# A change to a kernel

A Trainium2 kernel in raw Bass. Each change is traced through the code before it is run; then its result is given, and at the end why.

## The inputs

The reference program's inputs, by name, type and shape:

~~~text
x: float32 [16, 256, 256]
ctx_1024: float32 [16, 256, 256]
L0_attn_w_qkv: float32 [256, 768]
L0_attn_w_out: float32 [256, 256]
L0_xattn_igate_kernel: float32 [768, 4]
L0_xattn_igate_bias: float32 [4]
L0_xattn_fgate_kernel: float32 [768, 4]
L0_xattn_fgate_bias: float32 [4]
L0_xattn_outnorm_scale: float32 [256]
L0_ffn_centroids: float32 [16, 256]
L0_ffn_expert_biases: float32 [16]
L0_ffn_Wr: float32 [16, 256, 256]
L0_ffn_br: float32 [16, 256]
L0_ffn_Ws: float32 [2, 256, 256]
L0_ffn_bs: float32 [2, 256]
~~~

## The kernel

This version passes the check below. Parts that the changes do not touch are left out, as marked.

~~~python
import concourse.bass as bass
from concourse import mybir
from contextlib import ExitStack
from collections import namedtuple
B, T, C = 16, 256, 256
NT = T // 128
CH = C // 128
NHA, DA = 16, C // 16
NP = NHA // 2
NHX, DX = 4, C // 4
NE, NS = 16, 2
WS = 64.0
NEG = -1e30
PB = 4
JOBS = 6
Seq = namedtuple("Seq", "n half par")
LAGS = 6
def decoder_layer(nc, x, ctx, w_qkv, w_out, igk, igb, fgk, fgb, onorm, centT, ebias, WrT, br, WsT, bs, rope_cos, rope_sin, out):
    f32, f16, bf16, u32 = mybir.dt.float32, mybir.dt.float16, mybir.dt.bfloat16, mybir.dt.uint32
    ALU, ACT, AX = mybir.AluOpType, mybir.ActivationFunctionType, mybir.AxisListType
    stack = ExitStack()
    with stack:
        def sb(name, shape, dt=f32):
            return stack.enter_context(nc.sbuf_tensor(name, shape, dt))
        def sem(name):
            return stack.enter_context(nc.semaphore(name))
        ident = sb("ident", [128, 128])
        ident16 = sb("ident16", [128, 128], f16)
# ... lines 29 to 50 left out
        cent_l = sb("cent_l", [128, CH, NE], f16)
        ebias_bc = sb("ebias_bc", [128, NE])
        ball = sb("ball", [NE + NS, C])
        estage = sb("estage", [128, 2, CH, C])
        ew_h = sb("ew_h", [128, CH, NE + 1, C], f16)
        ew_l = sb("ew_l", [128, CH, NE + 1, C], f16)
        xin = [sb(f"xin{i}", [128, NT, C]) for i in range(2)]
        p_stats = sb("p_stats", [128, NT, 6])
        p_mv = sb("p_mv", [128, NT, 2])
# ... lines 60 to 68 left out
        kst = sb("kst", [128, NT, NHA, 64], f16)
        qT = [sb(f"qT{i}", [128, NP, T], f16) for i in range(2)]
        kT = [sb(f"kT{i}", [128, NP, T], f16) for i in range(2)]
        v17 = [sb(f"v17_{i}", [128, NT, NHA, DA + 1]) for i in range(2)]
        xres = [sb(f"xres{i}", [128, NT, C]) for i in range(2)]
        qmT = sb("qmT", [128, NP, T], f16)
        probs = [sb(f"probs{j}", [128, 1024]) for j in range(PB)]
        rec = sb("rec", [128, NT, NHA])
        o_n = sb("o_n", [128, NT, C])
        oT_h = sb("oT_h", [128, NT, CH, 128], f16)
# ... lines 79 to 136 left out
        acc = sb("acc", [128, NT, 2, C])
        fin = [sb(f"fin{i}", [128, NT, C]) for i in range(2)]
        ring = [stack.enter_context(nc.psum_tensor(f"ring{i}", [128, 1024], f32)) for i in range(2)]
        proj = stack.enter_context(nc.psum_tensor("proj", [128, 512], f32))
        tp = stack.enter_context(nc.psum_tensor("tp", [128, 512], f32))
        obank = stack.enter_context(nc.psum_tensor("obank", [128, 512], f32))
        rbank = stack.enter_context(nc.psum_tensor("rbank", [128, 512], f32))
        tp16 = tp[:, :].bitcast(f16).rearrange("p (a q) -> p a q", a=NP)
        w_in, pool_ready, w_hi, w_lo, g_sum, zeros_in = map(sem, ("w_in", "pool_ready", "w_hi", "w_lo", "g_sum", "zeros_in"))
        misc_in, dve_held, pe_held, pool_held, dve_g, pool_g = map(sem, ("misc_in", "dve_held", "pe_held", "pool_held", "dve_g", "pool_g"))
        x_in, xres_in, ctx_in = ([sem(f"{n}{i}") for i in range(2)] for n in ("x_in", "xres_in", "ctx_in"))
        names = ("p_var p_rstd p_xn p_xT p_xh p_xl p_qk p_roped p_rot p_hi p_lo p_tr p_te p_vp p_vev dve_p pool_p "
                 "s_done m_done q_rt q_rte t_done e_done k_done av_done n_done o_t o_h o_l w_done x1_done dve_q "
                 "c_cp r_var r_rstd r_xn r_tr r_th r_tl r_g r_ga r_sc r_at r_ac r_mb r_e r_em r_qk r_c r_h r_hn "
                 "r_gv r_gr r_n x2_done dve_r act_r pool_r").split()
        (p_var, p_rstd, p_xn, p_xT, p_xh, p_xl, p_qk, p_roped, p_rot, p_hi, p_lo, p_tr, p_te, p_vp, p_vev, dve_p, pool_p,
         s_done, m_done, q_rt, q_rte, t_done, e_done, k_done, av_done, n_done, o_t, o_h, o_l, w_done, x1_done, dve_q,
         c_cp, r_var, r_rstd, r_xn, r_tr, r_th, r_tl, r_g, r_ga, r_sc, r_at, r_ac, r_mb, r_e, r_em, r_qk, r_c, r_h, r_hn,
         r_gv, r_gr, r_n, x2_done, dve_r, act_r, pool_r) = map(sem, names)
        e_in = [sem("e_in0"), sem("e_in1")]
        e_ws, e_hi, e_lo = map(sem, ("e_ws", "e_hi", "e_lo"))
        (f_var, f_rstd, f_u, f_xu, f_ut, f_uh, f_ul, f_rt, f_lg, f_sh, f_ex, f_g, f_gt, f_gte, f_base, f_quad, f_comb, f_fin,
         f_baseread, dve_f, pool_f) = map(sem, ("f_var f_rstd f_u f_xu f_ut f_uh f_ul f_rt f_lg f_sh f_ex f_g f_gt f_gte "
                                                "f_base f_quad f_comb f_fin f_baseread dve_f pool_f").split())
        out_sent = [sem("out_sent0"), sem("out_sent1")]
        def wait(eng, s, value):
            if not isinstance(value, int) or value > 0:
                eng.wait_ge(s, value)
        def held(eng, s):
            eng.sem_inc(s, 1)
        def pipeline(body, engine, lags=LAGS, peel=6):
            def step(i):
                return [Seq(i - d, (i - d) // 2, (i - d) % 2) if 0 <= i - d < B else None for d in range(lags)]
            for i in range(peel):
                body(step(i))
            with engine.Fori(peel // 2, B // 2) as it:
                for u in range(2):
                    body([Seq(it * 2 + (u - d), it + (u - d) // 2, (u - d) % 2) for d in range(lags)])
            for i in range(B, B + lags - 1):
                body(step(i))
        USES = {
# ... lines 178 to 192 left out
        def bank_free(pe, bank, name, seqs):
            uses = USES[bank]
            at = [u[0] for u in uses].index(name)
            now = next(s.n + d for d, s in enumerate(seqs) if s is not None)
            for back in range(1, len(uses) + 1):
                _, lag, s, per, count = uses[(at - back) % len(uses)]
                n = now - lag - int(at < back)
                if not isinstance(n, int) or 0 <= n < B:
                    wait(pe, s, n * per + count)
                    return
        block = stack.enter_context(nc.Block())
        x_v = x.rearrange("b (t p) c -> b p t c", p=128)
        ctx_v = ctx.rearrange("b (t p) c -> b p t c", p=128)
        out_v = out.rearrange("b (t p) c -> b p t c", p=128)
        EXPERTS = NE + NS
        @block.sync
        def _(sp):
            sp.dma_start(xin[0][:], x_v[0]).then_inc(x_in[0], 16)
            sp.dma_start(wstage[:], w_qkv.rearrange("(c p) n -> p c n", p=128)).then_inc(w_in, 16)
            sp.dma_start(cos_t[:], rope_cos).then_inc(w_in, 16)
            sp.dma_start(sin_t[:], rope_sin).then_inc(w_in, 16)
            sp.dma_start(wostage[:], w_out.rearrange("(c p) n -> p c n", p=128)).then_inc(w_in, 16)
            sp.dma_start(gstage[:, 0], igk.rearrange("(c p) n -> p c n", p=128)).then_inc(w_in, 16)
            sp.dma_start(gstage[:, 1], fgk.rearrange("(c p) n -> p c n", p=128)).then_inc(w_in, 16)
            sp.dma_start(cent32[:], centT.rearrange("(c p) n -> p c n", p=128)).then_inc(w_in, 16)
            sp.wait_ge(zeros_in, 1)
            sp.dma_start(gbias[0:NHX, :], igb.rearrange("(h a) -> h a", a=1)).then_inc(misc_in, 16)
            sp.dma_start(gbias[32:32 + NHX, :], fgb.rearrange("(h a) -> h a", a=1)).then_inc(misc_in, 16)
            sp.dma_start(onorm_bc[:], onorm.partition_broadcast(128)).then_inc(misc_in, 16)
            sp.dma_start(ebias_bc[:], ebias.partition_broadcast(128)).then_inc(misc_in, 16)
            sp.dma_start(ball[0:NE, :], br).then_inc(misc_in, 16)
            sp.dma_start(ball[NE:NE + NS, :], bs).then_inc(misc_in, 16)
            def expert(k):
                if k >= 2:
                    sp.wait_ge(e_lo, k - 1)
                src = WrT[:, k] if k < NE else WsT[:, k - NE]
                sp.dma_start(estage[:, k % 2], src.rearrange("(c p) o -> p c o", p=128)).then_inc(e_in[k % 2], 16)
            sent = [0]
            def body(seqs):
                b = seqs[7]
                if b:
                    sp.wait_ge(f_fin, 2 * b.n + 2)
                    sp.dma_start(out_v[b.n], fin[b.par][:]).then_inc(out_sent[b.par], 16)
                b = seqs[0]
                if b and not (isinstance(b.n, int) and b.n == 0):
                    wait(sp, p_xn, b.n - 1)
                    sp.dma_start(xin[b.par][:], x_v[b.n]).then_inc(x_in[b.par], 16)
                b = seqs[2]
                if b:
                    wait(sp, x1_done, 2 * (b.n - 1))
                    sp.dma_start(xres[b.par][:], x_v[b.n]).then_inc(xres_in[b.par], 16)
                b = seqs[3]
                if b:
                    wait(sp, r_tr, b.n - 1)
                    wait(sp, c_cp, b.n - 1)
                    sp.dma_start(ctx_t[b.par][:], ctx_v[b.n]).then_inc(ctx_in[b.par], 16)
                if seqs[0] and isinstance(seqs[0].n, int):
                    for _ in range(4):
                        if sent[0] < EXPERTS:
                            expert(sent[0])
                            sent[0] += 1
            pipeline(body, nc.sync, lags=8, peel=8)
            for i in range(2):
                sp.wait_ge(out_sent[i], 16 * (B // 2))
        @block.gpsimd
        def _(pool):
# ... lines 259 to 276 left out
            g.memset(kst[:], 0.0)
            for i in range(2):
                g.memset(qst[i][:], 0.0)
                g.memset(v17[i][:], 1.0)
                g.memset(ctx65[i][:], 1.0)
            g.iota(iota16[:], pattern=[[1, NE]], base=0, channel_multiplier=0,
                   allow_small_or_imprecise_dtypes=True).then_inc(zeros_in, 1)
            pool.wait_ge(zeros_in, 3)
            g.memset(kst[:, :, :, 3 * DA:3 * DA + 1], 1.0)
            g.tensor_copy(ident16[:], ident[:])
# ... lines 287 to 296 left out
            def p_rstd_step(b):
                rstd(p_rs[:], p_ve[:], p_mv[:, :, 1], NT, 1e-5, p_var, b.n + 1,
                     lambda i: link(i, pool_p, b, 1, "p"), p_rstd)
# ... lines 300 to 302 left out
            def mask_probs(b, j):
                pool.wait_ge(e_done, JOBS * b.n + j + 1)
                held(pool, pool_held)
                if j < 2:
                    view = probs[j % PB][:, :].rearrange("p (a q) -> p a q", q=128)
                    pattern = [[0, 8], [1, 128]]
                else:
                    view = probs[j % PB][:, :].rearrange("p (a k q) -> p a k q", k=2, q=128)[:, :, 1, :]
                    pattern = [[0, 4], [1, 128]]
                g.affine_select(out=view, in_=view, compare_op=ALU.is_ge, fill=0.0, base=0, pattern=pattern,
                                channel_multiplier=-1).then_inc(k_done, 1)
            def ctx_copy(b):
                pool.wait_ge(ctx_in[b.par], 16 * (b.half + 1))
                wait(pool, r_h, 2 * (b.n - 1))
                held(pool, pool_held)
                for t in range(NT):
                    last = g.tensor_copy(ctx65[b.par][:, t, :, 0:DX], ctx_t[b.par][:, t].rearrange("p (h d) -> p h d", h=NHX))
                last.then_inc(c_cp, 1)
# ... lines 321 to 340 left out
            def f_sum(b):
                pool.wait_ge(f_u, b.n + 1)
                wait(pool, f_fin, 2 * (b.n - 1))
                g.tensor_tensor(xu[b.par][:], u_t[:], x2[:], ALU.add).then_inc(f_xu, 1)
            split = [0]
            def split_expert(k):
                if k == NE:
                    return split_shared()
                pool.wait_ge(e_in[k % 2], 16 * (k // 2 + 1))
                w, hi, lo = estage[:, k % 2], ew_h[:, :, k], ew_l[:, :, k]
                g.tensor_scalar(w, w, WS, None, ALU.mult).then_inc(e_ws, 1)
                pool.wait_ge(e_ws, k + 1)
                g.tensor_copy(hi, w).then_inc(e_hi, 1)
                pool.wait_ge(e_hi, k + 1)
                g.tensor_tensor(lo, w, hi, ALU.subtract).then_inc(e_lo, 1)
            def split_shared():
                for i in range(2):
                    pool.wait_ge(e_in[i], 16 * (NE // 2 + 1))
                w, hi, lo = estage[:, 0], ew_h[:, :, NE], ew_l[:, :, NE]
                g.tensor_tensor(w, w, estage[:, 1], ALU.add).then_inc(e_ws, 1)
                pool.wait_ge(e_ws, NE + 1)
                g.tensor_scalar(w, w, WS, None, ALU.mult).then_inc(e_ws, 1)
                pool.wait_ge(e_ws, NE + 2)
                g.tensor_copy(hi, w).then_inc(e_hi, 1)
                pool.wait_ge(e_hi, NE + 1)
                g.tensor_tensor(lo, w, hi, ALU.subtract).then_inc(e_lo, 1)
            def some_experts(count):
                for _ in range(count):
                    if split[0] <= NE:
                        split_expert(split[0])
                        split[0] += 1
            pool.wait_ge(misc_in, 96)
            def body(seqs):
                l0, l1, l2, l3, l4, l5 = seqs
                if l0: p_rstd_step(l0)
                if l3: r_rstd_step(l3)
                if l2: mask_probs(l2, 5)
                if l3: ctx_copy(l3)
                if l4: h_rstd_step(l4)
                if l1: mask_probs(l1, 0)
                if l4: finish_r(l4)
                if l1: mask_probs(l1, 1)
                if l4: f_rstd_step(l4)
                if l3: mask_E(l3)
                if l1: mask_probs(l1, 2)
                if l4: f_sum(l4)
                if l1: mask_probs(l1, 3)
                if l1: mask_probs(l1, 4)
                if l0 and isinstance(l0.n, int): some_experts(4)
            pipeline(body, nc.gpsimd)
        @block.scalar
        def _(act):
# ... lines 393 to 403 left out
            a.activation(wo_h[:], wostage[:], ACT.Copy, scale=WS)
            a.activation(gw_h[:], gsum[:], ACT.Copy, scale=WS)
            a.activation(cent_h[:], cent32[:], ACT.Copy, scale=WS).then_inc(w_hi, 1)
            def xT_hi(b):
                act.wait_ge(p_xT, b.n + 1)
                wait(act, p_vp, 2 * b.n)
                a.activation(xT_h[:].rearrange("p c q -> p (c q)"), tp[:], ACT.Copy).then_inc(p_xh, 1)
            def high_parts(b, t):
                act.wait_ge(p_rot, 2 * b.n + t + 1)
                wait(act, q_rt, 2 * (b.n - 2) + t + 1)
                wait(act, p_tr, 4 * (b.n - 1) + 2 * t + 2)
                q_to = qst[b.par][:, t].rearrange("p h (a s) -> p h a s", a=2)[:, :, :, 0:DA]
                k_to = kst[:, t, :, 0:2 * DA].rearrange("p h (a s) -> p h a s", a=2)
                a.activation(q_to, rot[:, 0].unsqueeze(2).broadcast_to([128, NHA, 2, DA]), ACT.Copy)
                a.activation(k_to, rot[:, 1].unsqueeze(2).broadcast_to([128, NHA, 2, DA]), ACT.Copy).then_inc(p_hi, 1)
            def transposed(b, n):
                t, is_k = divmod(n, 2)
                act.wait_ge(p_tr, 4 * b.n + n + 1)
                wait(act, t_done if is_k else s_done, JOBS * (b.n - 1))
                dst = (kT if is_k else qT)[b.par]
                a.activation(dst[:, :, bass.ts(t, 128)], tp16, ACT.Copy).then_inc(p_te, 1)
            def v_out(b, t):
                act.wait_ge(p_vp, 2 * b.n + t + 1)
                wait(act, av_done, JOBS * (b.n - 1))
                a.activation(v17[b.par][:, t, :, 0:DA], proj[:, 0:C].rearrange("p (h d) -> p h d", h=NHA), ACT.Copy,
                             scale=1.0 / WS).then_inc(p_vev, 1)
            def retransposed(b, t):
                act.wait_ge(q_rt, 2 * b.n + t + 1)
                wait(act, t_done, JOBS * (b.n - 1) + (2 if t == 0 else JOBS))
                a.activation(qmT[:, :, bass.ts(t, 128)], tp16, ACT.Copy).then_inc(q_rte, 1)
            def exp_job(b, j):
                act.wait_ge(t_done, JOBS * b.n + j + 1)
                wait(act, av_done, JOBS * b.n + j - PB + 1 if j >= PB else JOBS * (b.n - 1) + (j + PB if j + PB < JOBS else j) + 1)
                a.activation(probs[j % PB][:], ring[1][:], ACT.Exp, scale=DA ** -0.5).then_inc(e_done, 1)
            def oT_hi(b, t):
                act.wait_ge(o_t, 2 * b.n + t + 1)
                wait(act, w_done, 2 * (b.n - 1) + t + 1)
                a.activation(oT_h[:, t].rearrange("p c q -> p (c q)"), tp[:, 0:C], ACT.Copy).then_inc(o_h, 1)
            def tr_hi(b):
                act.wait_ge(r_tr, b.n + 1)
# ... lines 444 to 475 left out
            def gT_out(b):
                act.wait_ge(f_gt, b.n + 1)
                wait(act, f_base, 2 * b.n)
                a.activation(gT[:], rbank[0:NE + NS, 128:128 + T].rearrange("p (t q) -> p t q", t=NT), ACT.Copy).then_inc(f_gte, 1)
            def body(seqs):
                l0, l1, l2, l3, l4, l5 = seqs
                if l2: exp_job(l2, 5)
                if l5: gT_out(l5)
                if l0: xT_hi(l0)
                if l3: tr_hi(l3)
                if l1: retransposed(l1, 0)
                if l1: exp_job(l1, 0)
                if l2: oT_hi(l2, 0)
                if l0: high_parts(l0, 0)
                if l0: v_out(l0, 0)
                if l3: gate_acts(l3)
                if l1: exp_job(l1, 1)
                if l0: transposed(l0, 0)
                if l2: oT_hi(l2, 1)
                if l0: high_parts(l0, 1)
                if l3: columns(l3)
                if l3: decay(l3)
                if l0: transposed(l0, 1)
                if l1: retransposed(l1, 1)
                if l0: v_out(l0, 1)
                if l1: exp_job(l1, 2)
                if l0: transposed(l0, 2)
                if l4: uT_hi(l4)
                if l1: exp_job(l1, 3)
                if l0: transposed(l0, 3)
                if l4: softmax_exp(l4)
                if l1: exp_job(l1, 4)
            pipeline(body, nc.scalar)
        @block.vector
        def _(dve):
            v = nc.vector
# ... lines 512 to 535 left out
                for t in range(NT):
                    ins = v.bn_aggr(mv[:, t], stats[:, t])
                ins.then_inc(done, 1)
            def p_stats_step(b):
                dve.wait_ge(x_in[b.par], 16 * (b.half + 1))
                ln_stats(xin[b.par], p_stats, p_mv, dve_p, b, 3, "p", p_var)
            def normalize(dst, src, mv, rs, done):
                for t in range(NT):
                    last = v.tensor_scalar(dst[:, t], src[:, t], mv[:, t, 0:1], rs[:, t:t + 1], ALU.subtract, ALU.mult)
                last.then_inc(done, 1)
            def p_norm(b):
                dve.wait_ge(p_rstd, b.n + 1)
                wait(dve, p_xT, b.n)
                normalize(p_xn_t, xin[b.par], p_mv, p_rs, p_xn)
# ... lines 550 to 553 left out
            def p_rope(b, t):
                dve.wait_ge(p_qk, 2 * b.n + t + 1)
                qk = proj[:].rearrange("p (h i two) -> p h i two", h=2 * NHA, two=2)
                def table(tab):
                    return tab[:, t].rearrange("p (i two) -> p i two", two=2).unsqueeze(1).broadcast_to([128, 2 * NHA, DA // 2, 2])
                shape = "p (h i two) -> p h i two"
                v.tensor_tensor(rope_a[:].rearrange(shape, h=2 * NHA, two=2), qk, table(cos_t), ALU.mult)
                v.tensor_tensor(rope_b[:].rearrange(shape, h=2 * NHA, two=2), qk[:, :, :, ::-1], table(sin_t),
                                ALU.mult).then_inc(p_roped, 1)
                dve.wait_ge(p_roped, 2 * b.n + t + 1)
                v.tensor_tensor(rot[:].rearrange("p s h d -> p (s h d)"), rope_a[:], rope_b[:], ALU.add).then_inc(p_rot, 1)
            def p_low(b, t):
                dve.wait_ge(p_hi, 2 * b.n + t + 1)
                v.tensor_tensor(qst[b.par][:, t, :, DA:2 * DA], rot[:, 0], qst[b.par][:, t, :, 0:DA], ALU.subtract)
                v.tensor_tensor(kst[:, t, :, 2 * DA:3 * DA], rot[:, 1], kst[:, t, :, 0:DA], ALU.subtract).then_inc(p_lo, 1)
            def max_job(b, j):
                dve.wait_ge(s_done, JOBS * b.n + j + 1)
                src = ring[1]
                if j < 2:
                    t, pairs, keys = 0, slice(4 * j, 4 * j + 4), 128
                else:
                    t, pairs, keys = 1, slice(2 * (j - 2), 2 * (j - 2) + 2), T
                to = qst[b.par][:, t].rearrange("p (k r) s -> p r k s", r=2)[:, :, pairs, 3 * DA]
                v.tensor_reduce(to, src[:].rearrange("p (r k q) -> p r k q", r=2, q=keys), axis=AX.X, op=ALU.max,
                                negate=True).then_inc(m_done, 1)
            def o_norm(b, t):
                dve.wait_ge(av_done, JOBS * b.n + (2 if t == 0 else JOBS))
                wait(dve, o_t, 2 * (b.n - 1) + t + 1)
                o = obank[:, 0:NHA * (DA + 1)].rearrange("p (h d) -> p h d", h=NHA)
                link(v.reciprocal(rec[:, t], o[:, :, DA]), dve_q, b, 2, "q")
                v.tensor_tensor(o_n[:, t].rearrange("p (h d) -> p h d", h=NHA), o[:, :, 0:DA],
                                rec[:, t].unsqueeze(2).broadcast_to([128, NHA, DA]), ALU.mult).then_inc(n_done, 1)
            def oT_lo(b, t):
                dve.wait_ge(o_h, 2 * b.n + t + 1)
                v.tensor_tensor(oT_l[:, t].rearrange("p c q -> p (c q)"), tp[:, 0:C], oT_h[:, t].rearrange("p c q -> p (c q)"),
                                ALU.subtract).then_inc(o_l, 1)
            def residual(b, t):
                if t == 0:
                    dve.wait_ge(xres_in[b.par], 16 * (b.half + 1))
                    wait(dve, x2_done, b.n - 1)
                dve.wait_ge(w_done, 2 * b.n + t + 1)
                v.scalar_tensor_tensor(x1[b.par][:, t], proj[:, 0:C], 1.0 / WS, xres[b.par][:, t], ALU.mult,
                                       ALU.add).then_inc(x1_done, 1)
# ... lines 597 to 615 left out
            def weigh(b, c):
                if c == 0:
                    dve.wait_ge(r_em, b.n + 1)
                    wait(dve, r_h, 2 * b.n)
                dve.wait_ge(r_qk, 2 * b.n + c + 1)
                src = ring[1][:].rearrange("p (r q) -> p r q", r=2)[:, :, 0:384]
                v.scalar_tensor_tensor(C_t[:, 2 * c:2 * c + 2], src, DX ** -0.5, E_t[:, 2 * c:2 * c + 2], ALU.mult,
                                       ALU.mult).then_inc(r_c, 1)
            def h_scale(b, t):
                dve.wait_ge(r_h, 2 * b.n + t + 1)
                H = rbank[:, 0:NHX * (DX + 1)].rearrange("p (h d) -> p h d", h=NHX)
                link(v.scalar_tensor_tensor(nre[:, t], H[:, :, DX], -1.0, emd[:, t], ALU.mult, ALU.max), dve_r, b, KR, "h")
                link(v.tensor_tensor(nrm[:, t], H[:, :, DX], nre[:, t], ALU.max), dve_r, b, KR, "h")
                link(v.tensor_scalar(nre[:, t], nrm[:, t], 1e-6, None, ALU.add), dve_r, b, KR, "h")
                link(v.reciprocal(nrr[:, t], nre[:, t]), dve_r, b, KR, "h")
                v.tensor_tensor(hh[:, t], H[:, :, 0:DX], nrr[:, t].unsqueeze(2).broadcast_to([128, NHX, DX]),
                                ALU.mult).then_inc(r_hn, 1)
# ... lines 633 to 648 left out
            KG = 1 + 4
            KR = 8 + 2
# ... lines 651 to 700 left out
            KF = 1 + 1 + 8
            def combine(b, q):
                t, quad = divmod(q, 4)
                if q == 0:
                    dve.wait_ge(f_g, b.n + 1)
                    dve.wait_ge(f_xu, b.n + 1)
                if quad == 0:
                    wait(dve, f_fin, 2 * (b.n - 1) + t + 1)
                dve.wait_ge(f_quad, 8 * b.n + q + 1)
                src = ring[0][:].rearrange("p (e c) -> p e c", e=4)
                for k in range(4):
                    e = 4 * quad + k
                    to, g = acc[:, t, k % 2], gsc[b.par][:, t, e:e + 1]
                    if e == 1:
                        ins = v.tensor_scalar(to, src[:, k], g, None, ALU.mult)
                    else:
                        if e >= 2:
                            dve.wait_ge(f_comb, 32 * b.n + 16 * t + e - 1)
                        ins = v.scalar_tensor_tensor(to, src[:, k], g, xu[b.par][:, t] if e == 0 else to, ALU.mult, ALU.add)
                    ins.then_inc(f_comb, 1)
            def add_base(b, t):
                dve.wait_ge(f_base, 2 * b.n + t + 1)
                dve.wait_ge(f_comb, 32 * b.n + 16 * t + 16)
                v.scalar_tensor_tensor(acc[:, t, 0], proj[:, 0:C], 0.5 / WS, acc[:, t, 0], ALU.mult, ALU.add).then_inc(f_baseread, 1)
            def close(b, t):
                dve.wait_ge(f_baseread, 2 * b.n + t + 1)
                if t == 0:
                    wait(dve, out_sent[b.par], 16 * b.half)
                v.tensor_tensor(fin[b.par][:, t], acc[:, t, 0], acc[:, t, 1], ALU.add).then_inc(f_fin, 1)
            def body(seqs):
                l0, l1, l2, l3, l4, l5 = seqs
                if l0: p_stats_step(l0)
                if l3: r_stats_step(l3)
                if l1: max_job(l1, 2)
                if l0: p_norm(l0)
                if l5: combine(l5, 0)
                if l3: r_norm(l3)
                if l1: max_job(l1, 3)
                if l4: h_scale(l4, 0)
                if l0: p_xlo(l0)
                if l5: combine(l5, 1)
                if l3: tr_lo(l3)
                if l4: h_scale(l4, 1)
                if l1: max_job(l1, 4)
                if l4: h_stats_step(l4)
                if l0: p_rope(l0, 0)
                if l2: o_norm(l2, 1)
                if l5: combine(l5, 2)
                if l4: h_norm(l4)
                if l1: max_job(l1, 5)
                if l2: oT_lo(l2, 0)
                if l0: p_low(l0, 0)
                if l5: combine(l5, 3)
                if l3: scans(l3)
                if l0: p_rope(l0, 1)
                if l4: f_stats_step(l4)
                if l2: oT_lo(l2, 1)
                if l5: combine(l5, 4)
                if l4: f_norm(l4)
                if l0: p_low(l0, 1)
                if l1: o_norm(l1, 0)
                if l3: weigh(l3, 0)
                if l5: combine(l5, 5)
                if l5: add_base(l5, 0)
                if l2: residual(l2, 0)
                if l4: uT_lo(l4)
                if l0: max_job(l0, 0)
                if l5: close(l5, 0)
                if l5: combine(l5, 6)
                if l4: logits(l4)
                if l3: weigh(l3, 1)
                if l5: combine(l5, 7)
                if l4: top_two(l4)
                if l5: add_base(l5, 1)
                if l2: residual(l2, 1)
                if l0: max_job(l0, 1)
                if l5: close(l5, 1)
            pipeline(body, nc.vector)
        @block.tensor
        def _(pe):
            m = nc.tensor
            def split_product(dst, pieces, skip=False):
                for k, (lhsT, rhs) in enumerate(pieces):
                    last = m.matmul(dst, lhsT, rhs, start=k == 0, stop=k == len(pieces) - 1)
                return last
# ... lines 786 to 826 left out
            def scoresT(b, j):
# ... lines 828 to 836 left out
                for k, pair in enumerate(pairs):
                    for kt in range(t + 1):
                        for r in range(2):
                            rows = slice(64 * r, 64 * r + 64)
                            last = m.matmul(out4[:, r, k, kt], kT[b.par][rows, pair, bass.ts(kt, 128)],
                                            qmT[rows, pair, bass.ts(t, 128)], start=True, stop=True)
                last.then_inc(t_done, 1)
            def values(b, j):
                if j in (0, 2):
                    bank_free(pe, "obank", "o0" if j == 0 else "o1", cur[0])
                    pe.wait_ge(p_vev, 2 * b.n + (1 if j == 0 else 2))
                pe.wait_ge(k_done, JOBS * b.n + j + 1)
                o = obank[:, 0:NHA * (DA + 1)].rearrange("p (h d) -> p h d", h=NHA)
                t = 0 if j < 2 else 1
                pairs = range(4 * j, 4 * j + 4) if j < 2 else range(2 * (j - 2), 2 * (j - 2) + 2)
                pr = probs[j % PB][:].rearrange("p (r k a q) -> p r k a q", r=2, k=len(pairs), q=128)
                for r in range(2):
                    for k, pair in enumerate(pairs):
                        head = 2 * pair + r
                        for kt in range(t + 1):
                            last = m.matmul(o[:, head], pr[:, r, k, kt], v17[b.par][:, kt, head], start=kt == 0, stop=kt == t)
                last.then_inc(av_done, 1)
            def oT(b, t):
                pe.wait_ge(n_done, 2 * b.n + t + 1)
                for c in range(CH):
                    last = m.transpose(tp[:, bass.ts(c, 128)], o_n[:, t, bass.ts(c, 128)], ident[:])
                last.then_inc(o_t, 1)
            def project_out(b, t):
                pe.wait_ge(o_l, 2 * b.n + t + 1)
# ... lines 866 to 910 left out
            def xvalues(b, t):
# ... lines 912 to 915 left out
                H = rbank[:, 0:NHX * (DX + 1)].rearrange("p (h d) -> p h d", h=NHX)
# ... lines 917 to 934 left out
            QK, V = slice(0, 2 * C), slice(2 * C, 3 * C)
# ... lines 936 to 955 left out
                last.then_inc(f_gt, 1)
            def base(b, t):
                pe.wait_ge(f_gte, b.n + 1)
                pieces = split_u(b, t, lambda c: ew_h[:, c, NE], lambda c: ew_l[:, c, NE])
                split_product(proj[:, 0:C], pieces + [(gT[:, t], ball[:])]).then_inc(f_base, 1)
            def quad(b, q):
                bank_free(pe, "ring0", f"c{q}", cur[0])
                if isinstance(b.n, int) and b.n == 0 and q == 0:
                    pe.wait_ge(e_lo, NE + 1)
                t, k = divmod(q, 4)
                for half in range(2):
                    es = slice(4 * k + 2 * half, 4 * k + 2 * half + 2)
# ... lines 968 to 1028 left out
def kernel(**inputs):
# ... lines 1030 to 1032 left out
    def lay(a):
        return np.ascontiguousarray(a)
# ... lines 1035 to 1037 left out
    sin = np.repeat(np.sin(ang), 2, axis=1) / WS * np.tile([-1.0, 1.0], DA // 2)
# ... lines 1039 to 1051 left out
    args = [nc.dram_tensor(f"in_{k}", a.shape, mybir.dt.from_np(a.dtype), kind="ExternalInput").ap() for k, a in arrays.items()]
    args.append(nc.dram_tensor("out_y", (B, T, C), mybir.dt.float32, kind="ExternalOutput").ap())
# ... lines 1054 to 1057 left out
~~~

## The check

Each version is built for the chip and then run in the instruction-level simulator with its race detector on. The run must end, and the outputs must be finite and agree with the reference within bounds. A version can fail by a data race, a semaphore race, a deadlock, NaN or inf, wrong values, a read of memory that it has not written, or a refusal by the build. The simulator fills memory that was never written with NaN and refuses most reads of bytes that still belong to an earlier tile.

## Change 1, to the kernel above

~~~diff
--- before.py
+++ after.py
@@ -11,7 +11,7 @@
 NE, NS = 16, 2
 WS = 64.0
 NEG = -1e30
-PB = 4
+PB = 3
 JOBS = 6
 Seq = namedtuple("Seq", "n half par")
 LAGS = 6
@@ -22,6 +22,7 @@
     with stack:
         def sb(name, shape, dt=f32):
             return stack.enter_context(nc.sbuf_tensor(name, shape, dt))
+        EB = 4
         def sem(name):
             return stack.enter_context(nc.semaphore(name))
         ident = sb("ident", [128, 128])
@@ -51,7 +52,7 @@
         cent_l = sb("cent_l", [128, CH, NE], f16)
         ebias_bc = sb("ebias_bc", [128, NE])
         ball = sb("ball", [NE + NS, C])
-        estage = sb("estage", [128, 2, CH, C])
+        estage = sb("estage", [128, EB, CH, C])
         ew_h = sb("ew_h", [128, CH, NE + 1, C], f16)
         ew_l = sb("ew_l", [128, CH, NE + 1, C], f16)
         xin = [sb(f"xin{i}", [128, NT, C]) for i in range(2)]
@@ -69,10 +70,13 @@
         kst = sb("kst", [128, NT, NHA, 64], f16)
         qT = [sb(f"qT{i}", [128, NP, T], f16) for i in range(2)]
         kT = [sb(f"kT{i}", [128, NP, T], f16) for i in range(2)]
-        v17 = [sb(f"v17_{i}", [128, NT, NHA, DA + 1]) for i in range(2)]
+        v17_h = [sb(f"v17_h{i}", [128, NT, NHA, DA + 1], f16) for i in range(2)]
+        v17_l = [sb(f"v17_l{i}", [128, NT, NHA, DA + 1], f16) for i in range(2)]
         xres = [sb(f"xres{i}", [128, NT, C]) for i in range(2)]
         qmT = sb("qmT", [128, NP, T], f16)
-        probs = [sb(f"probs{j}", [128, 1024]) for j in range(PB)]
+        probs = [sb(f"probs{i}", [128, 1024]) for i in range(2)]
+        probs_h = [sb(f"probs_h{i}", [128, 1024], f16) for i in range(PB)]
+        probs_l = [sb(f"probs_l{i}", [128, 1024], f16) for i in range(PB)]
         rec = sb("rec", [128, NT, NHA])
         o_n = sb("o_n", [128, NT, C])
         oT_h = sb("oT_h", [128, NT, CH, 128], f16)
@@ -145,16 +149,16 @@
         w_in, pool_ready, w_hi, w_lo, g_sum, zeros_in = map(sem, ("w_in", "pool_ready", "w_hi", "w_lo", "g_sum", "zeros_in"))
         misc_in, dve_held, pe_held, pool_held, dve_g, pool_g = map(sem, ("misc_in", "dve_held", "pe_held", "pool_held", "dve_g", "pool_g"))
         x_in, xres_in, ctx_in = ([sem(f"{n}{i}") for i in range(2)] for n in ("x_in", "xres_in", "ctx_in"))
-        names = ("p_var p_rstd p_xn p_xT p_xh p_xl p_qk p_roped p_rot p_hi p_lo p_tr p_te p_vp p_vev dve_p pool_p "
-                 "s_done m_done q_rt q_rte t_done e_done k_done av_done n_done o_t o_h o_l w_done x1_done dve_q "
+        names = ("p_var p_rstd p_xn p_xT p_xh p_xl p_qk p_roped p_rot p_hi p_lo p_tr p_te p_vp p_vh p_vev dve_p pool_p "
+                 "s_done m_done q_rt q_rte t_done e_done k_done ph_done pl_done av_done n_done o_t o_h o_l w_done x1_done dve_q "
                  "c_cp r_var r_rstd r_xn r_tr r_th r_tl r_g r_ga r_sc r_at r_ac r_mb r_e r_em r_qk r_c r_h r_hn "
                  "r_gv r_gr r_n x2_done dve_r act_r pool_r").split()
-        (p_var, p_rstd, p_xn, p_xT, p_xh, p_xl, p_qk, p_roped, p_rot, p_hi, p_lo, p_tr, p_te, p_vp, p_vev, dve_p, pool_p,
-         s_done, m_done, q_rt, q_rte, t_done, e_done, k_done, av_done, n_done, o_t, o_h, o_l, w_done, x1_done, dve_q,
+        (p_var, p_rstd, p_xn, p_xT, p_xh, p_xl, p_qk, p_roped, p_rot, p_hi, p_lo, p_tr, p_te, p_vp, p_vh, p_vev, dve_p, pool_p,
+         s_done, m_done, q_rt, q_rte, t_done, e_done, k_done, ph_done, pl_done, av_done, n_done, o_t, o_h, o_l, w_done, x1_done, dve_q,
          c_cp, r_var, r_rstd, r_xn, r_tr, r_th, r_tl, r_g, r_ga, r_sc, r_at, r_ac, r_mb, r_e, r_em, r_qk, r_c, r_h, r_hn,
          r_gv, r_gr, r_n, x2_done, dve_r, act_r, pool_r) = map(sem, names)
-        e_in = [sem("e_in0"), sem("e_in1")]
-        e_ws, e_hi, e_lo = map(sem, ("e_ws", "e_hi", "e_lo"))
+        e_in = [sem(f"e_in{i}") for i in range(EB)]
+        e_sum, e_hi, e_lo = map(sem, ("e_sum", "e_hi", "e_lo"))
         (f_var, f_rstd, f_u, f_xu, f_ut, f_uh, f_ul, f_rt, f_lg, f_sh, f_ex, f_g, f_gt, f_gte, f_base, f_quad, f_comb, f_fin,
          f_baseread, dve_f, pool_f) = map(sem, ("f_var f_rstd f_u f_xu f_ut f_uh f_ul f_rt f_lg f_sh f_ex f_g f_gt f_gte "
                                                 "f_base f_quad f_comb f_fin f_baseread dve_f pool_f").split())
@@ -200,6 +204,9 @@
                 if not isinstance(n, int) or 0 <= n < B:
                     wait(pe, s, n * per + count)
                     return
+        def experts_of(seqs, count):
+            first = EB * (seqs[0].n - 1) if seqs[0] and isinstance(seqs[0].n, int) else count
+            return [k for k in range(first, first + EB) if 0 <= k < count]
         block = stack.enter_context(nc.Block())
         x_v = x.rearrange("b (t p) c -> b p t c", p=128)
         ctx_v = ctx.rearrange("b (t p) c -> b p t c", p=128)
@@ -223,11 +230,10 @@
             sp.dma_start(ball[0:NE, :], br).then_inc(misc_in, 16)
             sp.dma_start(ball[NE:NE + NS, :], bs).then_inc(misc_in, 16)
             def expert(k):
-                if k >= 2:
-                    sp.wait_ge(e_lo, k - 1)
+                if k >= EB:
+                    sp.wait_ge(e_lo, k - EB + 1)
                 src = WrT[:, k] if k < NE else WsT[:, k - NE]
-                sp.dma_start(estage[:, k % 2], src.rearrange("(c p) o -> p c o", p=128)).then_inc(e_in[k % 2], 16)
-            sent = [0]
+                sp.dma_start(estage[:, k % EB], src.rearrange("(c p) o -> p c o", p=128)).then_inc(e_in[k % EB], 16)
             def body(seqs):
                 b = seqs[7]
                 if b:
@@ -246,11 +252,8 @@
                     wait(sp, r_tr, b.n - 1)
                     wait(sp, c_cp, b.n - 1)
                     sp.dma_start(ctx_t[b.par][:], ctx_v[b.n]).then_inc(ctx_in[b.par], 16)
-                if seqs[0] and isinstance(seqs[0].n, int):
-                    for _ in range(4):
-                        if sent[0] < EXPERTS:
-                            expert(sent[0])
-                            sent[0] += 1
+                for k in experts_of(seqs, EXPERTS):
+                    expert(k)
             pipeline(body, nc.sync, lags=8, peel=8)
             for i in range(2):
                 sp.wait_ge(out_sent[i], 16 * (B // 2))
@@ -277,7 +280,8 @@
             g.memset(kst[:], 0.0)
             for i in range(2):
                 g.memset(qst[i][:], 0.0)
-                g.memset(v17[i][:], 1.0)
+                g.memset(v17_h[i][:], WS)
+                g.memset(v17_l[i][:], 0.0)
                 g.memset(ctx65[i][:], 1.0)
             g.iota(iota16[:], pattern=[[1, NE]], base=0, channel_multiplier=0,
                    allow_small_or_imprecise_dtypes=True).then_inc(zeros_in, 1)
@@ -304,13 +308,16 @@
                 pool.wait_ge(e_done, JOBS * b.n + j + 1)
                 held(pool, pool_held)
                 if j < 2:
-                    view = probs[j % PB][:, :].rearrange("p (a q) -> p a q", q=128)
+                    view = probs[j % 2][:, :].rearrange("p (a q) -> p a q", q=128)
                     pattern = [[0, 8], [1, 128]]
                 else:
-                    view = probs[j % PB][:, :].rearrange("p (a k q) -> p a k q", k=2, q=128)[:, :, 1, :]
+                    view = probs[j % 2][:, :].rearrange("p (a k q) -> p a k q", k=2, q=128)[:, :, 1, :]
                     pattern = [[0, 4], [1, 128]]
                 g.affine_select(out=view, in_=view, compare_op=ALU.is_ge, fill=0.0, base=0, pattern=pattern,
                                 channel_multiplier=-1).then_inc(k_done, 1)
+            def probs_low(b, j):
+                pool.wait_ge(ph_done, JOBS * b.n + j + 1)
+                g.tensor_tensor(probs_l[j % PB][:], probs[j % 2][:], probs_h[j % PB][:], ALU.subtract).then_inc(pl_done, 1)
             def ctx_copy(b):
                 pool.wait_ge(ctx_in[b.par], 16 * (b.half + 1))
                 wait(pool, r_h, 2 * (b.n - 1))
@@ -342,51 +349,29 @@
                 pool.wait_ge(f_u, b.n + 1)
                 wait(pool, f_fin, 2 * (b.n - 1))
                 g.tensor_tensor(xu[b.par][:], u_t[:], x2[:], ALU.add).then_inc(f_xu, 1)
-            split = [0]
-            def split_expert(k):
-                if k == NE:
-                    return split_shared()
-                pool.wait_ge(e_in[k % 2], 16 * (k // 2 + 1))
-                w, hi, lo = estage[:, k % 2], ew_h[:, :, k], ew_l[:, :, k]
-                g.tensor_scalar(w, w, WS, None, ALU.mult).then_inc(e_ws, 1)
-                pool.wait_ge(e_ws, k + 1)
-                g.tensor_copy(hi, w).then_inc(e_hi, 1)
-                pool.wait_ge(e_hi, k + 1)
-                g.tensor_tensor(lo, w, hi, ALU.subtract).then_inc(e_lo, 1)
-            def split_shared():
-                for i in range(2):
-                    pool.wait_ge(e_in[i], 16 * (NE // 2 + 1))
-                w, hi, lo = estage[:, 0], ew_h[:, :, NE], ew_l[:, :, NE]
-                g.tensor_tensor(w, w, estage[:, 1], ALU.add).then_inc(e_ws, 1)
-                pool.wait_ge(e_ws, NE + 1)
-                g.tensor_scalar(w, w, WS, None, ALU.mult).then_inc(e_ws, 1)
-                pool.wait_ge(e_ws, NE + 2)
-                g.tensor_copy(hi, w).then_inc(e_hi, 1)
-                pool.wait_ge(e_hi, NE + 1)
-                g.tensor_tensor(lo, w, hi, ALU.subtract).then_inc(e_lo, 1)
-            def some_experts(count):
-                for _ in range(count):
-                    if split[0] <= NE:
-                        split_expert(split[0])
-                        split[0] += 1
             pool.wait_ge(misc_in, 96)
             def body(seqs):
                 l0, l1, l2, l3, l4, l5 = seqs
                 if l0: p_rstd_step(l0)
                 if l3: r_rstd_step(l3)
                 if l2: mask_probs(l2, 5)
+                if l2: probs_low(l2, 5)
                 if l3: ctx_copy(l3)
                 if l4: h_rstd_step(l4)
                 if l1: mask_probs(l1, 0)
                 if l4: finish_r(l4)
+                if l1: probs_low(l1, 0)
                 if l1: mask_probs(l1, 1)
+                if l1: probs_low(l1, 1)
                 if l4: f_rstd_step(l4)
                 if l3: mask_E(l3)
                 if l1: mask_probs(l1, 2)
+                if l1: probs_low(l1, 2)
                 if l4: f_sum(l4)
                 if l1: mask_probs(l1, 3)
+                if l1: probs_low(l1, 3)
                 if l1: mask_probs(l1, 4)
-                if l0 and isinstance(l0.n, int): some_experts(4)
+                if l1: probs_low(l1, 4)
             pipeline(body, nc.gpsimd)
         @block.scalar
         def _(act):
@@ -404,6 +389,13 @@
             a.activation(wo_h[:], wostage[:], ACT.Copy, scale=WS)
             a.activation(gw_h[:], gsum[:], ACT.Copy, scale=WS)
             a.activation(cent_h[:], cent32[:], ACT.Copy, scale=WS).then_inc(w_hi, 1)
+            def expert_hi(seqs, place):
+                for k in experts_of(seqs, NE + 1)[place:place + 1]:
+                    if k < NE:
+                        act.wait_ge(e_in[k % EB], 16 * (k // EB + 1))
+                    else:
+                        act.wait_ge(e_sum, 1)
+                    a.activation(ew_h[:, :, k], estage[:, k % EB], ACT.Copy, scale=WS).then_inc(e_hi, 1)
             def xT_hi(b):
                 act.wait_ge(p_xT, b.n + 1)
                 wait(act, p_vp, 2 * b.n)
@@ -425,16 +417,20 @@
             def v_out(b, t):
                 act.wait_ge(p_vp, 2 * b.n + t + 1)
                 wait(act, av_done, JOBS * (b.n - 1))
-                a.activation(v17[b.par][:, t, :, 0:DA], proj[:, 0:C].rearrange("p (h d) -> p h d", h=NHA), ACT.Copy,
-                             scale=1.0 / WS).then_inc(p_vev, 1)
+                a.activation(v17_h[b.par][:, t, :, 0:DA], proj[:, 0:C].rearrange("p (h d) -> p h d", h=NHA),
+                             ACT.Copy).then_inc(p_vh, 1)
             def retransposed(b, t):
                 act.wait_ge(q_rt, 2 * b.n + t + 1)
                 wait(act, t_done, JOBS * (b.n - 1) + (2 if t == 0 else JOBS))
                 a.activation(qmT[:, :, bass.ts(t, 128)], tp16, ACT.Copy).then_inc(q_rte, 1)
             def exp_job(b, j):
                 act.wait_ge(t_done, JOBS * b.n + j + 1)
-                wait(act, av_done, JOBS * b.n + j - PB + 1 if j >= PB else JOBS * (b.n - 1) + (j + PB if j + PB < JOBS else j) + 1)
-                a.activation(probs[j % PB][:], ring[1][:], ACT.Exp, scale=DA ** -0.5).then_inc(e_done, 1)
+                wait(act, pl_done, JOBS * b.n + j - 1)
+                a.activation(probs[j % 2][:], ring[1][:], ACT.Exp, scale=DA ** -0.5).then_inc(e_done, 1)
+            def probs_high(b, j):
+                act.wait_ge(k_done, JOBS * b.n + j + 1)
+                wait(act, av_done, JOBS * b.n + j - PB + 1)
+                a.activation(probs_h[j % PB][:], probs[j % 2][:], ACT.Copy).then_inc(ph_done, 1)
             def oT_hi(b, t):
                 act.wait_ge(o_t, 2 * b.n + t + 1)
                 wait(act, w_done, 2 * (b.n - 1) + t + 1)
@@ -482,29 +478,39 @@
                 if l2: exp_job(l2, 5)
                 if l5: gT_out(l5)
                 if l0: xT_hi(l0)
+                if l2: probs_high(l2, 5)
+                expert_hi(seqs, 0)
                 if l3: tr_hi(l3)
                 if l1: retransposed(l1, 0)
                 if l1: exp_job(l1, 0)
                 if l2: oT_hi(l2, 0)
                 if l0: high_parts(l0, 0)
+                if l1: probs_high(l1, 0)
                 if l0: v_out(l0, 0)
                 if l3: gate_acts(l3)
+                expert_hi(seqs, 1)
                 if l1: exp_job(l1, 1)
                 if l0: transposed(l0, 0)
                 if l2: oT_hi(l2, 1)
+                if l1: probs_high(l1, 1)
                 if l0: high_parts(l0, 1)
                 if l3: columns(l3)
                 if l3: decay(l3)
                 if l0: transposed(l0, 1)
                 if l1: retransposed(l1, 1)
                 if l0: v_out(l0, 1)
+                expert_hi(seqs, 2)
                 if l1: exp_job(l1, 2)
                 if l0: transposed(l0, 2)
+                if l1: probs_high(l1, 2)
                 if l4: uT_hi(l4)
                 if l1: exp_job(l1, 3)
                 if l0: transposed(l0, 3)
+                if l1: probs_high(l1, 3)
                 if l4: softmax_exp(l4)
+                expert_hi(seqs, 3)
                 if l1: exp_job(l1, 4)
+                if l1: probs_high(l1, 4)
             pipeline(body, nc.scalar)
         @block.vector
         def _(dve):
@@ -536,9 +542,15 @@
                 for t in range(NT):
                     ins = v.bn_aggr(mv[:, t], stats[:, t])
                 ins.then_inc(done, 1)
-            def p_stats_step(b):
-                dve.wait_ge(x_in[b.par], 16 * (b.half + 1))
-                ln_stats(xin[b.par], p_stats, p_mv, dve_p, b, 3, "p", p_var)
+            def expert_lo(seqs, place):
+                for k in experts_of(seqs, NE + 1)[place:place + 1]:
+                    w = estage[:, k % EB]
+                    if k == NE:
+                        for i in (k, k + 1):
+                            dve.wait_ge(e_in[i % EB], 16 * (i // EB + 1))
+                        v.tensor_tensor(w, w, estage[:, (k + 1) % EB], ALU.add).then_inc(e_sum, 1)
+                    dve.wait_ge(e_hi, k + 1)
+                    v.scalar_tensor_tensor(ew_l[:, :, k], w, WS, ew_h[:, :, k], ALU.mult, ALU.subtract).then_inc(e_lo, 1)
             def normalize(dst, src, mv, rs, done):
                 for t in range(NT):
                     last = v.tensor_scalar(dst[:, t], src[:, t], mv[:, t, 0:1], rs[:, t:t + 1], ALU.subtract, ALU.mult)
@@ -566,6 +578,10 @@
                 dve.wait_ge(p_hi, 2 * b.n + t + 1)
                 v.tensor_tensor(qst[b.par][:, t, :, DA:2 * DA], rot[:, 0], qst[b.par][:, t, :, 0:DA], ALU.subtract)
                 v.tensor_tensor(kst[:, t, :, 2 * DA:3 * DA], rot[:, 1], kst[:, t, :, 0:DA], ALU.subtract).then_inc(p_lo, 1)
+            def v_low(b, t):
+                dve.wait_ge(p_vh, 2 * b.n + t + 1)
+                v.tensor_tensor(v17_l[b.par][:, t, :, 0:DA], proj[:, 0:C].rearrange("p (h d) -> p h d", h=NHA),
+                                v17_h[b.par][:, t, :, 0:DA], ALU.subtract).then_inc(p_vev, 1)
             def max_job(b, j):
                 dve.wait_ge(s_done, JOBS * b.n + j + 1)
                 src = ring[1]
@@ -714,16 +730,19 @@
                     if e == 1:
                         ins = v.tensor_scalar(to, src[:, k], g, None, ALU.mult)
                     else:
-                        if e >= 2:
+                        if t == 1 and e == 12:
+                            dve.wait_ge(f_baseread, 2 * b.n + 2)
+                        elif e >= 2:
                             dve.wait_ge(f_comb, 32 * b.n + 16 * t + e - 1)
                         ins = v.scalar_tensor_tensor(to, src[:, k], g, xu[b.par][:, t] if e == 0 else to, ALU.mult, ALU.add)
                     ins.then_inc(f_comb, 1)
             def add_base(b, t):
                 dve.wait_ge(f_base, 2 * b.n + t + 1)
-                dve.wait_ge(f_comb, 32 * b.n + 16 * t + 16)
+                dve.wait_ge(f_comb, 32 * b.n + (16 if t == 0 else 28))
                 v.scalar_tensor_tensor(acc[:, t, 0], proj[:, 0:C], 0.5 / WS, acc[:, t, 0], ALU.mult, ALU.add).then_inc(f_baseread, 1)
             def close(b, t):
                 dve.wait_ge(f_baseread, 2 * b.n + t + 1)
+                dve.wait_ge(f_comb, 32 * b.n + 16 * (t + 1))
                 if t == 0:
                     wait(dve, out_sent[b.par], 16 * b.half)
                 v.tensor_tensor(fin[b.par][:, t], acc[:, t, 0], acc[:, t, 1], ALU.add).then_inc(f_fin, 1)
@@ -739,41 +758,47 @@
                 if l4: h_scale(l4, 0)
                 if l0: p_xlo(l0)
                 if l5: combine(l5, 1)
+                expert_lo(seqs, 0)
                 if l3: tr_lo(l3)
                 if l4: h_scale(l4, 1)
                 if l1: max_job(l1, 4)
+                if l5: combine(l5, 2)
+                if l0: p_rope(l0, 0)
                 if l4: h_stats_step(l4)
-                if l0: p_rope(l0, 0)
                 if l2: o_norm(l2, 1)
-                if l5: combine(l5, 2)
+                if l1: max_job(l1, 5)
                 if l4: h_norm(l4)
-                if l1: max_job(l1, 5)
                 if l2: oT_lo(l2, 0)
                 if l0: p_low(l0, 0)
+                if l0: v_low(l0, 0)
                 if l5: combine(l5, 3)
                 if l3: scans(l3)
+                expert_lo(seqs, 1)
                 if l0: p_rope(l0, 1)
                 if l4: f_stats_step(l4)
                 if l2: oT_lo(l2, 1)
                 if l5: combine(l5, 4)
                 if l4: f_norm(l4)
                 if l0: p_low(l0, 1)
+                if l0: v_low(l0, 1)
+                if l5: add_base(l5, 0)
+                if l3: weigh(l3, 0)
+                if l2: residual(l2, 0)
                 if l1: o_norm(l1, 0)
-                if l3: weigh(l3, 0)
                 if l5: combine(l5, 5)
-                if l5: add_base(l5, 0)
-                if l2: residual(l2, 0)
+                expert_lo(seqs, 2)
                 if l4: uT_lo(l4)
                 if l0: max_job(l0, 0)
                 if l5: close(l5, 0)
                 if l5: combine(l5, 6)
+                if l3: weigh(l3, 1)
                 if l4: logits(l4)
-                if l3: weigh(l3, 1)
+                if l5: add_base(l5, 1)
                 if l5: combine(l5, 7)
-                if l4: top_two(l4)
-                if l5: add_base(l5, 1)
                 if l2: residual(l2, 1)
                 if l0: max_job(l0, 1)
+                if l4: top_two(l4)
+                expert_lo(seqs, 3)
                 if l5: close(l5, 1)
             pipeline(body, nc.vector)
         @block.tensor
@@ -845,16 +870,20 @@
                 if j in (0, 2):
                     bank_free(pe, "obank", "o0" if j == 0 else "o1", cur[0])
                     pe.wait_ge(p_vev, 2 * b.n + (1 if j == 0 else 2))
-                pe.wait_ge(k_done, JOBS * b.n + j + 1)
+                pe.wait_ge(pl_done, JOBS * b.n + j + 1)
                 o = obank[:, 0:NHA * (DA + 1)].rearrange("p (h d) -> p h d", h=NHA)
                 t = 0 if j < 2 else 1
                 pairs = range(4 * j, 4 * j + 4) if j < 2 else range(2 * (j - 2), 2 * (j - 2) + 2)
-                pr = probs[j % PB][:].rearrange("p (r k a q) -> p r k a q", r=2, k=len(pairs), q=128)
+                ph, pl = (x[j % PB][:].rearrange("p (r k a q) -> p r k a q", r=2, k=len(pairs), q=128) for x in (probs_h, probs_l))
+                vh, vl = v17_h[b.par], v17_l[b.par]
                 for r in range(2):
                     for k, pair in enumerate(pairs):
                         head = 2 * pair + r
+                        pieces = []
                         for kt in range(t + 1):
-                            last = m.matmul(o[:, head], pr[:, r, k, kt], v17[b.par][:, kt, head], start=kt == 0, stop=kt == t)
+                            hi, lo = ph[:, r, k, kt], pl[:, r, k, kt]
+                            pieces += [(hi, vh[:, kt, head]), (hi, vl[:, kt, head]), (lo, vh[:, kt, head])]
+                        last = split_product(o[:, head], pieces)
                 last.then_inc(av_done, 1)
             def oT(b, t):
                 pe.wait_ge(n_done, 2 * b.n + t + 1)
@@ -956,12 +985,14 @@
                 last.then_inc(f_gt, 1)
             def base(b, t):
                 pe.wait_ge(f_gte, b.n + 1)
+                if isinstance(b.n, int) and b.n == 0 and t == 0:
+                    pe.wait_ge(e_lo, NE + 1)
                 pieces = split_u(b, t, lambda c: ew_h[:, c, NE], lambda c: ew_l[:, c, NE])
                 split_product(proj[:, 0:C], pieces + [(gT[:, t], ball[:])]).then_inc(f_base, 1)
             def quad(b, q):
                 bank_free(pe, "ring0", f"c{q}", cur[0])
                 if isinstance(b.n, int) and b.n == 0 and q == 0:
-                    pe.wait_ge(e_lo, NE + 1)
+                    pe.wait_ge(e_lo, NE)
                 t, k = divmod(q, 4)
                 for half in range(2):
                     es = slice(4 * k + 2 * half, 4 * k + 2 * half + 2)
~~~

### Trace

1. Inventory of the diff, in order.
   - `PB` goes from 4 to 3, `EB = 4` is added, and `estage` gets four slots.
   - `v17` becomes fp16 `v17_h` and `v17_l`. `probs` becomes two fp32 buffers plus three `probs_h` and three `probs_l` in fp16.
   - Semaphores `p_vh`, `ph_done`, `pl_done` and `e_sum` are added, `e_ws` is dropped, and `e_in` has four members.
   - `experts_of` is added; SP's `expert` uses modulus `EB`.
   - Pool: new memsets, `mask_probs` on `j % 2`, new `probs_low`, expert splitting removed.
   - Scalar: `expert_hi`, `v_out` to `v17_h`, `exp_job`, `probs_high`, new calls in `body`.
   - Vector: the three lines of `p_stats_step` are deleted and `expert_lo` stands there; `v_low` is added, the waits in `combine`, `add_base` and `close` change, and `body` is reordered.
   - Tensor: `values` makes three-part products; `base` and `quad` get new `e_lo` waits.

2. Space. `estage` per partition goes from 2*2*256*4 = 4096 to 8192 bytes. The probability buffers go from 4*4096 = 16384 to 2*4096 + 6*2048 = 20480 bytes. The values stay at 2*2*16*17*4 = 2*(2*2*16*17*2) = 4352 bytes. Growth is 8192 bytes; the full total cannot be formed from the printed lines.

3. `experts_of`. With n=0, `first` is -4 and the list is empty. With n=1 it gives 0..3, and n=4 gives 12..15. With n=5 it gives 16 for count 17, and 16, 17 for count 18. In the dynamic loop n is not an int, and in the drain `seqs[0]` is None, so both are empty. Every expert is issued once. SP's peel of 8 adds n=6 and 7, whose ranges start at 20 and 24 and are empty.

4. Can an `estage` slot be overwritten early? Expert 4 waits `e_lo` >= 1, and the increment for expert 0 comes from the last reader of slot 0. Expert 17 reuses slot 1 and waits for 14, which is the completion of expert 13. For k=16 the semaphore `e_in[0]` must be 80, from k=0,4,8,12,16. `e_in[1]` must also be 80, from 1,5,9,13,17. The counts agree. The sum raises `e_sum`, Scalar reads after it, and Vector reads `w` again only after `e_hi` >= 17, which follows `e_sum`.

5. Does expert 16 add a cycle? In trip 5 Scalar stops in `expert_hi(seqs, 0)` until `e_sum`. Vector raises it only after `max_job(l1, 3)`, `h_scale(l4, 0)`, `p_xlo` and `combine(l5, 1)`. Scalar's `retransposed(l1, 0)` and `exp_job(l1, 0)` lie behind that stop. Whether `scores(l1, 3)` on the Tensor queue stands behind `scoresT(l1, 0)` on `ring[1]` depends on the left-out `USES` table and Tensor body. This stays open as a possible deadlock.

6. Probabilities. Let J = 6n + j. `exp_job` writes `probs[j % 2]` after `pl_done` >= J-1, so job J-2 is finished by its last reader, `probs_low`; six is even, so parity carries across batches. J=2 waits for 1, J=11 for 10. `probs_high` writes slot `j % 3` after `av_done` >= J-2, which is completion of job J-3. `probs_low` follows `ph_done` >= J+1 and inherits that order. `values` waits `pl_done` >= J+1, which covers both halves.

7. Masking and values. `probs_high` waits `k_done` and sees the masked block. `v_low` waits `p_vh`, reads `proj` and `v17_h`, and raises `p_vev`, which `values` still awaits. The Vector instruction has one PSUM input and one SBUF input. The Trainium skill's PSUM page limits VectorE to one PSUM tensor input, so this is legal. The third operand of each product is initialised: `v17_h` to `WS` and `v17_l` to zero, including column `DA`. Numerator and denominator both carry `WS`, so `o_norm` cancels the scale.

8. Is `proj` released too soon? The release entry is in the left-out part of `USES`; `p_vev` keeps its name and count and is now raised by the last reader. The choice of semaphore there cannot be confirmed from the print.

9. `combine` and `add_base`. For t=1, quads 4 to 6 bring `f_comb` to 32n+28. `add_base(1)` waits for exactly that, then raises `f_baseread` to 2n+2. `combine(7)` at e=12 waits for it before touching `acc[:, 1, 0]`. At e=13 the wait is 32n+28, the completion of e=11, which is the previous writer of `acc[:, 1, 1]`. `close` adds a wait for 32n+32. For t=0, `add_base` runs after quad 4, when `f_comb` >= 32n+16 is already reachable. No race appears.

10. The `e_lo` waits. `quad` of batch 0 needs 16, reached by experts 0..15 in trip 4, before `l5` exists. `base` needs 17, and expert 16's low part is at place 0 of trip 5, ahead of `add_base`. That place is subject only to step 5.

11. The Vector definitions. The old text had `def p_stats_step(b)` with `dve.wait_ge(x_in[b.par], 16 * (b.half + 1))` and `ln_stats(xin[b.par], p_stats, p_mv, dve_p, b, 3, "p", p_var)`. The diff removes all three lines and puts `def expert_lo(seqs, place)` in their place. Is the function defined anew elsewhere? No `+` line defines it. The hunk headers tell whether anything is hidden: the Scalar body hunk ends at offset +6 (511 to 517) and the next begins 536 to 542, also +6. That next hunk ends at +12, and 566 to 578 is +12; 714 to 730 is +16; 739 to 758 is +19. No insertion of a moved definition fits between them.

12. Is it still called? The first line of Vector's `body` is `if l0: p_stats_step(l0)`. The body hunk begins later, at `if l4: h_scale(l4, 0)`, and does not remove the call. In trip i=0, `step(0)` gives `l0 = Seq(0, 0, 0)`, a non-empty tuple and therefore true. Python looks up `p_stats_step` in the enclosing scopes and finds nothing, unless another definition of the same name sits in the left-out lines. Nothing printed points to such a definition.

13. The lookup happens while instructions are being generated, before any race, wait or value exists. The build of Vector's block stops with an undefined name.

14. Weighing. The split arithmetic, slot reuse and counts in steps 4, 6, 7 and 9 close. The possible cycle of step 5 needs hidden queue order and would be met only in simulation. The missing definition is met in the first trip of building, on every schedule. The forecast is that the build fails.

Verdict before the run: the build refuses it (chance of passing: 7 in 100).

### Result

The version passed the check.

## Why change 1 passed

A near version failed with a data race:

~~~text
RaceCondition: Single-core race (core 0)
READ(acc) without proper synchronization with prior op WRITE(acc) which is DVE instruction #2201, but this READ is only synchronized with DVE instructions through #2200.
Prior Instruction I-4499 : DVE TensorScalarPtr wait:S[f_comb]>=509 out=[dt.float32@acc_set+512:[[1024, 128], [1, 256]]] in=[dt.float32@ring0_set+512:[[1024, 128], [1, 256]], dt.float32@gsc1_set+30:[[32, 128], [1, 1]], dt.float32@acc_set+512:[[1024, 128], [1, 256]]] op0=AluOpType.mult reverse0=False op1=AluOpType.add reverse1=False apply_transpose=False is_tensor_scalar_addr=False is_scalar_tensor_tensor=True is_tensor_tensor_scan=False negate_second_output=False  update:S[f_comb]++1
[cut]
~~~

From that version to this one:

~~~diff
--- before.py
+++ after.py
@@ -743,4 +743,5 @@
             def close(b, t):
                 dve.wait_ge(f_baseread, 2 * b.n + t + 1)
+                dve.wait_ge(f_comb, 32 * b.n + 16 * (t + 1))
                 if t == 0:
                     wait(dve, out_sent[b.par], 16 * b.half)
~~~

The easiest place to break is `close(b, 1)`. `body` now issues `add_base(l5, 1)` before `combine(l5, 7)`, and `add_base` waits only for `f_comb` >= 32n+28. The `f_baseread` it raises therefore no longer covers e=12 to 15, which write `acc[:, 1]` afterwards.

In `combine`, e=14 waits for e=12 and e=15 waits for e=13. Nothing there waits for e=14 or e=15. The added `dve.wait_ge(f_comb, 32 * b.n + 16 * (t + 1))` does, before `close` reads both halves.

The near version lacks that one line. Its message names a write with `wait:S[f_comb]>=509`, output `acc_set+512` and scalar `gsc1_set+30`. With n=15, t=1, e=14 the code gives 480+16+13 = 509, offset 512 and index 16+14 = 30. #2201 is thus e=14. "Through #2200" is e=13, which e=15's wait for 510 covers. The reader is not named; it is likely `close(15, 1)`.

In the old kernel `add_base` waited for 32n+32 when t=1, so `f_baseread` covered everything.

The rule comes from the message, and the Trainium skill's VectorE page agrees: queue order and the DRAIN do not make a read after a write on that engine safe. The near version on a chip: not run.

The trace in hindsight. The forecast was wrong. Steps 11 to 13 went wrong. They took the removal of `def p_stats_step(b)`, with `if l0: p_stats_step(l0)` still called, as proof of an undefined name. The passing run shows that the name resolves. The printed offsets only exclude a net change in line count; they do not show that no definition stands in unprinted text. Step 12 named that possibility and step 14 still ranked the fault as certain on every schedule.

Step 9 recited the wait in `close` without asking what it protects. Counting `f_comb` over `combine(7)` would have shown e=14 and e=15 covered by no other wait on `f_comb`. This is the real risk, and the printed code settles it.

Step 5 left a possible cycle through `e_sum` open. The passing version runs to its end, so it does not deadlock in the simulator. The counts of steps 2, 4 and 6 stand on recount.

To carry over. When a step that used to wait for the last accumulation is moved ahead of some of them on VectorE, list which completions its semaphore still covers and check that the final reader waits for the rest.
